# A change to a kernel

A Trainium2 kernel in raw Bass. Each change is traced through the code before it is run; then its result is given, and at the end why.

## The inputs

From the reference program:

~~~python
kernel_name = 'mk_sandwich_d2_jaxref_r8_407d20'
~~~

The reference program's inputs, by name, type and shape:

~~~text
L0_attn_z: float32 [16, 512, 128]
L0_attn_ln_scale: float32 [128]
L0_attn_ln_bias: float32 [128]
L0_attn_w_qkv: float32 [128, 384]
L0_attn_w_proj: float32 [128, 128]
L0_attn_b_proj: float32 [128]
L0_ffn_kernel: bfloat16 [128, 128]
L0_ffn_input_scale: float32 [1]
L0_ffn_kernel_scale: float32 [1]
L0_ffn_bias: bfloat16 [128]
L1_attn_W_in: float32 [512, 128]
L1_attn_conv_w: float32 [256, 1, 4]
L1_attn_conv_b: float32 [256]
L1_attn_W_gates: float32 [512, 256]
L1_attn_b_gates: float32 [512]
L1_attn_forget_base: float32 [256]
L1_attn_W_out: float32 [128, 256]
L1_attn_gamma1: float32 [128]
L1_attn_gamma2: float32 [128]
L1_attn_W_grow: float32 [512, 128]
L1_attn_W_shrink: float32 [128, 256]
L1_ffn_w_gate: float32 [128, 8]
L1_ffn_w_expert: float32 [128, 128]
L1_ffn_b_expert: float32 [128]
~~~

## The kernel

This version passes the check below. Parts that the changes do not touch are left out, as marked.

~~~python
from contextlib import ExitStack
import concourse.bass as bass
from concourse import mybir
ALU = mybir.AluOpType
ACT = mybir.ActivationFunctionType
AX_X = mybir.AxisListType.X
F32 = mybir.dt.float32
BF16 = mybir.dt.bfloat16
U32 = mybir.dt.uint32
P = 128
D = 128
EPS = 1e-5
TWO_ONES = 1.0 + 0x3F80 / 2.0 ** 23
def wait(eng, sem, value):
    if isinstance(value, int):
        if value > 0:
            eng.wait_ge(sem, value)
    else:
        eng.wait_ge(sem, value)
def wait_apart(eng, sem, value, past_wait):
    wait(eng, sem, value)
    if not isinstance(value, int):
        eng.sem_inc(past_wait, 1)
# ... lines 24 to 43 left out
def attention_phase(nc, ctx, sems, psum, x_in, x_all, w, consts, NB):
    C = x_in.shape[1] // P
# ... lines 46 to 52 left out
    KROWS = SPLIT * HD
    MROWS = 2
# ... lines 55 to 110 left out
    x_loaded, past_wait = sems["x_loaded"], sems["past_wait"]
# ... lines 112 to 118 left out
    def live(i, off):
        return not isinstance(i, int) or 0 <= i + off < NB
# ... lines 121 to 128 left out
    def tensor(pe, i, par, extra=None, steps=range(32)):
        def score_max(p, c):
# ... lines 131 to 137 left out
            for h in (1, 0):
                rows = slice(64 * h, 64 * h + KROWS)
                mm = nc.tensor.matmul(score_ps[c % 2][:, h, :], q_stack[bpar][rows, j, c * P:(c + 1) * P],
                                      k_stack[bpar][rows, j, :], start=True, stop=True)
            mm.then_inc(s["max_ps"], 1)
        def score_t(slot, g):
# ... lines 144 to 149 left out
            rows = slice(64 * h, 64 * h + KROWS + MROWS)
            nc.tensor.matmul(st_ps[h][:, :], k_stack[par][rows, p, c * P:(c + 1) * P],
                             q_stack[par][rows, p, :], start=True, stop=True).then_inc(s["st_ready"], 1)
# ... lines 153 to 333 left out
    def vector(dve, i, par, extra=None, steps=range(32)):
# ... lines 335 to 347 left out
        def split_max(half, b):
# ... lines 349 to 354 left out
            nc.vector.tensor_tensor(max_parts[:, :, :, 1], m, max_parts[:, :, :, 0], ALU.subtract)\
                .then_inc(s["max_split"], 1)
        def behind(u):
            q = s["quant_step"]
            b = i - 2
            if u == 0 and live(i, -2):
                wait(dve, q, 9 * b + 5)
                nc.vector.tensor_scalar(y_absmax[:, :], y_absmax[:, :], 464.0, 464.0, ALU.max, ALU.subtract)\
# ... lines 363 to 411 left out
            if u == 28 and live(i, -1):
                wait(dve, q, 9 * b + 3)
                wait(dve, s["yT_ps"], b)
                nc.vector.tensor_tensor(y_q[:, :, :].rearrange("p c d -> p (c d)"), y_sum[:, :], y_grid[:, :],
                                        ALU.subtract).then_inc(q, 1)
# ... lines 417 to 443 left out
    def per_token(x):
        return x.unsqueeze(2).to_broadcast([P, C, D])
    PARTS = ("z_res", "zn", "x1", "f_b", "y", "split", "x2", "x2_out")
    def pool(gp, i, par, extra=None, parts=PARTS):
        TT, TS = nc.gpsimd.tensor_tensor, nc.gpsimd.tensor_scalar
# ... lines 449 to 453 left out
        def split(n, parts, rest):
            b = i + 2
            wait_apart(gp, s[n + "_hi"], 2 * (b + 1), past_wait)
            TT(rest[:, :], rest[:, :], parts[:, 0, :], ALU.subtract).then_inc(s[n + "_lo"], 1)
# ... lines 458 to 460 left out
            TT(parts[:, 2, :], rest[:, :], parts[:, 1, :], ALU.subtract).then_inc(s[n + "_lo"], 1)
        if "z_res" in parts and live(i, -1):
# ... lines 463 to 465 left out
            TT(z_res[:, :, :], x_of(b), per_token(mean_rs[:, b, 0, :]), ALU.subtract).then_inc(q, 1)
            wait_apart(gp, q, at0 + 1, past_wait)
            TT(z_res[:, :, :], z_res[:, :, :], per_token(mean_rs[:, b, 1, :]), ALU.mult).then_inc(q, 1)
# ... lines 469 to 473 left out
        if "zn" in parts and live(i, 2):
# ... lines 475 to 492 left out
            TT(centred[:, :, :], x_of(b), per_token(mean_rs[:, b, 0, :]), ALU.subtract).then_inc(q, 1)
            wait_apart(gp, q, at0 + 9, past_wait)
            wait_apart(gp, s["znT_ps"], b, past_wait)
            TT(zn[:, :, :], centred[:, :, :], per_token(t(5)), ALU.mult).then_inc(s["zn_ready"], 1)
# ... lines 497 to 517 left out
        if "y" in parts and live(i, -1):
# ... lines 519 to 522 left out
            TT(att_c[:, :, :], x_of(b), per_token(mv_c[:, :, 0]), ALU.subtract).then_inc(q, 1)
# ... lines 524 to 527 left out
            TT(y_bf[:, :, :], att_c[:, :, :], per_token(t(1)), ALU.mult).then_inc(q, 1)
# ... lines 529 to 535 left out
        if "x2" in parts and live(i, -2):
# ... lines 537 to 542 left out
            TT(f_c[:, :, :], f_b[:, :, :], per_token(tiny_bf[:, 0, :]), ALU.subtract).then_inc(q, 1)
# ... lines 544 to 550 left out
        if "x2_out" in parts and live(i, -2):
# ... lines 552 to 554 left out
            TT(f_c[:, :, :], f_c[:, :, :], per_token(t(7)), ALU.mult).then_inc(q, 1)
# ... lines 556 to 607 left out
def hawk_moe_phase(nc, ctx, sems, psum, x_all, slots, padded, acc_y, spare, ahead, w, consts, out, NB, T):
    C = T // P
# ... lines 610 to 626 left out
    stats = {n: (sb(f"bn_{n}", [P, C, 6]), sb(f"mv_{n}", [P, C, 2])) for n in ("t", "x3", "y", "y_odd")}
# ... lines 628 to 647 left out
    names = ("stat_x2_raw stat_x2 root_x rs_x2_step xn_step xn_ready xT_ps xT_ready xc_ps xc_copied conv_init conv_step gate_ps gate_ready "
# ... lines 649 to 651 left out
             "stat_x3_raw stat_x3 rs_x3_step h4_ready h4T_ps h4T_ready y_ps y_ready stat_y_raw stat_y rs_y_step "
             "taps_set top_step exps_ready route_step count_step cum_ready place_step yc_ready yn_ready yn_part x4_ready").split()
    s = {n: ctx.enter_context(nc.semaphore("l1_" + n)) for n in names}
    past_wait = sems["past_wait"]
    def live(i, off):
        return not isinstance(i, int) or 0 <= i + off < NB
# ... lines 658 to 672 left out
        TT, TS = nc.gpsimd.tensor_tensor, nc.gpsimd.tensor_scalar
# ... lines 674 to 681 left out
    def normed_x(gp, b):
        TT = nc.gpsimd.tensor_tensor
        per_token = lambda x: x.unsqueeze(2).to_broadcast([P, C, D])
        rows = lambda x: x.rearrange("p (c d) -> p c d", c=C)
        wait_apart(gp, s["xT_ps"], b, past_wait)
        wait_apart(gp, s["root_x"], b + 1, past_wait)
        TT(rows(xn), rows(x_all[:, b, :]), per_token(mv_x2[:, b, :, 0]), ALU.subtract).then_inc(s["xn_step"], 1)
        wait_apart(gp, s["xn_step"], b + 1, past_wait)
        TT(rows(xn), rows(xn), per_token(rs_x2[:, 2, b, :]), ALU.mult).then_inc(s["xn_ready"], 1)
# ... lines 691 to 976 left out
            par = i % 2
            if live(i, 0):
                wait(act, s["gate_ps"], i + 1)
                wait(act, s["gh_ready"], 2 * (i - 1))
                A(gate_g[par], pair0[:, :, :], ACT.Gelu).then_inc(s["gate_ready"], 1)
        def residual(i):
            par = i % 2
            if live(i, -1):
                b = i - 1
                wait(act, s["rs_x2_step"], 4 * (b + 1))
                wait(act, s["t_ready"], b - 1)
                wait(act, s["xn2_ready"], b - 1)
                for c in range(C):
                    A(zx[(par + 1) & 1][:, c * D:(c + 1) * D], x_all[:, b, c * D:(c + 1) * D], ACT.Identity,
                      bias=rs_x2[:, 3, b, c:c + 1], scale=rs_x2[:, 1, b, c:c + 1])\
                        .then_inc(s["z3_ready"], 1)
        if drain:
            decay(NB)
            route_exps(NB)
            square(NB)
            gate_in(NB)
            one_minus(NB)
            root(NB)
            mean_square(NB)
            residual(NB)
            nc.scalar.preload_act_table_set("gelu_and_others")
            xn2_t(NB)
            grow_gelu(NB)
            mean_square(NB + 1)
            xn2_t(NB + 1)
            h4_t(NB)
            grow_gelu(NB + 1)
            route_exps(NB + 1)
            h4_t(NB + 1)
            route_exps(NB + 2)
            h4_t(NB + 2)
            route_exps(NB + 3)
        else:
            decay(i)
            route_exps(i)
            point(between, i, "alpha")
            mean_square(i)
            square(i)
            x_t(i)
            one_minus(i)
            root(i)
            point(between, i, "root")
            nc.scalar.preload_act_table_set("gelu_and_others")
            gate_in(i)
            point(between, i, "inp")
            xn2_t(i)
            convolved(i)
            point(between, i, "conv")
            grow_gelu(i)
            h4_t(i)
            gate(i)
            point(between, i, "gate")
            nc.scalar.preload_act_table_set("exp_and_others")
            residual(i)
    def vector(dve, i, par, between=None, drain=False):
        TT, TS, STT = nc.vector.tensor_tensor, nc.vector.tensor_scalar, nc.vector.scalar_tensor_tensor
        chunk = lambda x: (lambda c: x[:, c * D:(c + 1) * D])
        x_chunk = lambda b: (lambda c: x_all[:, b, c * D:(c + 1) * D])
        par1 = (par + 1) & 1
        def raw(which, name, src):
            raw_stats(nc, stats[which][0], src, s[f"stat_{name}_raw"], C)
        def aggregate(which, name, b):
            mean_var(nc, dve, *stats[which], s[f"stat_{name}_raw"], s[f"stat_{name}"], C, b, past_wait)
        def scaled(dst, src, mv, r, done):
            for c in range(C):
                TS(dst[:, c * D:(c + 1) * D], src(c), mv[:, c, 0:1], r[:, c:c + 1], ALU.subtract, ALU.mult)\
                    .then_inc(done, 1)
        def taps(which):
            q, at = s["conv_step"], (TAPS - 1) * i
            for tap in which:
                if tap == 0:
                    wait(dve, s["xc_copied"], i + 1)
                    wait(dve, s["conv_init"], 2 * i + 1)
                else:
                    wait(dve, q, at + tap)
# ... lines 1057 to 1063 stand in the diff
            nc.vector.tensor_reduce(top[:, 0, :].rearrange("p (n c) -> p n c", n=2), log_ps, AX_X, ALU.max)\
                .then_inc(q, 1)
        def below_largest(i):
            b, q = i - 4, s["top_step"]
            wait(dve, q, 2 * b + 1)
            wait(dve, s["route_step"], 5 * b)
            wait(dve, s["exps_ready"], b)
            TT(by_bank(shifted[:, :, :]), log_ps,
# ... lines 1072 to 1077 stand in the diff
                b = i - 4
                y, which = y_of(i)
                wait(dve, s["y_ps"], b + 1)
                if i > NB + 2:
                    largest(i)
                    below_largest(i)
                if i > NB + 1:
                    wait(dve, s["x4_ready"], b - 1)
                else:
                    wait(dve, s["yc_ready"], b)
                TT(y.rearrange("p (n c d) -> p n c d", n=2, c=2), y_ps,
                   consts["b_expert"][:, :].unsqueeze(1).unsqueeze(1).to_broadcast([P, 2, 2, D]), ALU.add).then_inc(s["y_ready"], 1)
                if i <= NB + 2:
                    largest(i)
                wait(dve, s["y_ready"], b + 1)
                raw(which, "y", chunk(y))
                if i <= NB + 2:
                    below_largest(i)
                    stats_y(i)
        def routed_out(i):
            b = i - 4
            y, which = y_of(i)
            wait(dve, s["rs_y_step"], 5 * (b + 1))
            scaled(y, chunk(y), stats[which][1], rs["y"][:, 2, :], s["yn_part"])
            wait(dve, s["yn_part"], C * (i - NB))
            TT(x_all[:, b, :], x_all[:, b, :], y, ALU.add).then_inc(s["x4_ready"], 1)
        def ranks(i):
            if live(i, -4):
                b = i - 4
                q, at = s["route_step"], 5 * b
                wait(dve, s["top_step"], 2 * (b + 1))
                STT(ranked[:, :, :], shifted[:, :, :], 0.0, consts["rev"][:, :, :], ALU.is_ge, ALU.mult).then_inc(q, 1)
                wait(dve, q, at + 1)
                nc.vector.tensor_reduce(top[:, 1, :], ranked[:, :, :], AX_X, ALU.max).then_inc(q, 1)
                wait(dve, q, at + 2)
                wait(dve, s["cum_ready"], b)
                wait(dve, s["place_step"], 3 * b)
                TT(chosen[:, :, :], consts["rev"][:, :, :], top[:, 1, :].unsqueeze(2).to_broadcast([P, C, E]),
                   ALU.is_equal).then_inc(q, 1)
        def sum_h(i):
            par = i % 2
            if live(i, -2):
                b = i - 2
                wait(dve, s["wout_ps"], b + 1)
                wait(dve, s["z3_ready"], C * (b + 1))
                TT(zx[par], zx[par], bank_o[:, :], ALU.add).then_inc(s["xh_ready"], 1)
        def sum_t(i):
            par1 = (i + 1) % 2
            if live(i, -3):
                b = i - 3
                wait(dve, s["shrink_ps"], b + 1)
                wait(dve, s["x3_ready"], b)
                TT(t, zx[par1], bank_y[:, :], ALU.add).then_inc(s["t_ready"], 1)
                wait(dve, s["t_ready"], b + 1)
                raw("t", "t", chunk(t))
        def stats_t(i):
            if live(i, -3):
                aggregate("t", "t", i - 3)
        def stats_ahead(i):
            if i in (5, 6):
                x2_stats(dve, EARLY + i - 5)
        def exps_sum(i):
            if live(i, -4):
                b = i - 4
                q, at = s["route_step"], 5 * b
                wait(dve, s["exps_ready"], b + 1)
                nc.vector.tensor_reduce(top[:, 2, :], exps[:, :, :], AX_X, ALU.add).then_inc(q, 1)
        def exps_inv(i):
            if live(i, -4):
                b = i - 4
                q, at = s["route_step"], 5 * b
                wait(dve, q, at + 4)
                wait(dve, s["rs_y_step"], 5 * b - 4)
                nc.vector.reciprocal(top[:, 3, :], top[:, 2, :]).then_inc(q, 1)
        def norm_t(i):
            if live(i, -3):
                b = i - 3
                wait(dve, s["rs_t_step"], 2 * (b + 1))
                scaled(t, chunk(t), stats["t"][1], rs["t"][:, 1, :], s["tn_ready"])
        def counts_of(i):
# ... lines 1158 to 1184 left out
        def place_sum(i):
            if live(i, -4):
# ... lines 1187 to 1194 left out
                wait(dve, s["rs_y_step"], 5 * b)
# ... lines 1196 to 1199 left out
        def norm_x3(i):
            if live(i, -3):
# ... lines 1202 to 1204 left out
                scaled(h4, x_chunk(b), stats["x3"][1], rs["x3"][:, 1, :], s["h4_ready"])
# ... lines 1206 to 1272 left out
            routed_out(NB + 2)
            routed(NB + 3)
            ranks(NB + 3)
            exps_sum(NB + 3)
            exps_inv(NB + 3)
            stats_y(NB + 3)
            place(NB + 3)
            place_sum(NB + 3)
            routed_out(NB + 3)
        else:
            routed(i)
            sum_h(i)
            point(between, i, "xh")
            sum_t(i)
            stats_t(i)
            ranks(i)
            stats_ahead(i)
            exps_sum(i)
            exps_inv(i)
            norm_t(i)
            counts_of(i)
            raw_x3(i)
            stats_x3(i)
            gated_in(i)
            point(between, i, "u")
            place(i)
            place_sum(i)
            first_tap(i)
            norm_x3(i)
            other_taps(i)
            point(between, i, "taps")
            scan(i)
            grow_mul(i)
            point(between, i, "grown")
    def pool(gp, i, par, between=None, drain=False):
        TT, TS = nc.gpsimd.tensor_tensor, nc.gpsimd.tensor_scalar
        half_neg = consts["pow"][:, 0, :]
        per_token = lambda x: x.unsqueeze(2).to_broadcast([P, C, D])
        rows = lambda x: x.rearrange("p (c d) -> p c d", c=C)
        def rsqrt(name, b):
            q, mv, r = s[f"rs_{name}_step"], stats[name][1], rs[name]
            wait_apart(gp, s[f"stat_{name}"], C * (b + 1), past_wait)
            TS(r[:, 0, :], mv[:, :, 1], EPS, None, ALU.add).then_inc(q, 1)
            wait_apart(gp, q, 2 * b + 1, past_wait)
            TT(r[:, 1, :], r[:, 0, :], half_neg, ALU.pow).then_inc(q, 1)
        def x4(b):
            wait_apart(gp, s["yn_ready"], b + 1, past_wait)
            TT(x_all[:, b, :], x_all[:, b, :], acc_y, ALU.add).then_inc(s["x4_ready"], 1)
        def x_normed(i):
            if live(i, 0) and i > 3:
                normed_x(gp, i)
        def x4_late(i):
            if live(i, -5) and i <= NB:
                x4(i - 5)
        def norm_h(i):
            par = i % 2
            if live(i, -2):
                b = i - 2
                q, r = s["rs_h_step"], rs["h"]
                wait_apart(gp, s["stat_h"], C * (b + 1), past_wait)
                TS(r[:, 0, :], h_sum[:, :], 1.0 / D, None, ALU.mult).then_inc(q, 1)
                wait_apart(gp, q, 2 * b + 1, past_wait)
                TT(r[:, 2, :], r[:, 0, :], half_neg, ALU.pow).then_inc(q, 1)
                wait_apart(gp, q, 2 * b + 2, past_wait)
                wait_apart(gp, s["xn2T_ps"], b, past_wait)
                TT(rows(xn2), rows(zx[par]), per_token(r[:, 2, :]), ALU.mult).then_inc(s["xn2_ready"], 1)
        def root_t(i):
            if live(i, -3):
                rsqrt("t", i - 3)
        def root_ahead(i):
            if live(i, 1) and i > 2:
                root_x(gp, i + 1)
        def x3_sum(i):
            if live(i, -3):
                b = i - 3
                wait_apart(gp, s["tn_ready"], C * (b + 1), past_wait)
                TT(x_all[:, b, :], x_all[:, b, :], t, ALU.add).then_inc(s["x3_ready"], 1)
        def roots_ahead(i):
            if live(i, 0) and i > 1:
                roots_z(gp, i)
# ... lines 1353 to 1358 stand in the diff
                q, at = s["rs_y_step"], 5 * b
                wait_apart(gp, s["route_step"], 5 * (b + 1), past_wait)
# ... lines 1361 to 1376 stand in the diff
                wait_apart(gp, s["place_step"], 3 * (b + 1), past_wait)
                wait_apart(gp, s["rs_y_step"], 5 * b + 4, past_wait)
                TT(rs["y"][:, 2, :], rs["y"][:, 1, :], top[:, 7, :], ALU.mult).then_inc(s["rs_y_step"], 1)
                if i > NB:
                    return
                wait_apart(gp, s["yc_ready"], b + 1, past_wait)
                wait_apart(gp, s["rs_y_step"], 5 * (b + 1), past_wait)
                TT(rows(acc_y), rows(acc_y), per_token(rs["y"][:, 2, :]), ALU.mult).then_inc(s["yn_ready"], 1)
                if i >= NB:
                    x4(b)
        def gate_mul(i):
            par = i % 2
            if live(i, -1):
                b = i - 1
                wait_apart(gp, s["h_ready"], 2 * (b + 1), past_wait)
                wait_apart(gp, s["gate_ready"], b + 1, past_wait)
                wait_apart(gp, s["wout_ps"], b, past_wait)
                for n in range(2):
                    TT(gh[:, n, :], h[:, n, :], gate_g[(par + 1) & 1][:, n, :], ALU.mult).then_inc(s["gh_ready"], 1)
        if drain:
            routed_root(NB - 1)
# ... lines 1398 to 1403 stand in the diff
            x3_sum(NB)
            routed_sum(NB)
            norm_h(NB + 1)
            root_x3(NB)
            root_t(NB + 1)
            x3_sum(NB + 1)
            root_x3(NB + 1)
            root_t(NB + 2)
            x3_sum(NB + 2)
            root_x3(NB + 2)
            routed_root(NB + 1)
            routed_sum(NB + 1)
            routed_root(NB + 2)
            routed_sum(NB + 2)
            routed_root(NB + 3)
            routed_sum(NB + 3)
        else:
            x_normed(i)
            routed_root(i - 1)
            norm_h(i)
            point(between, i, "xn2")
            root_t(i)
            root_ahead(i)
            x3_sum(i)
            routed_sum(i - 1)
            root_x3(i)
# ... lines 1430 to 1435 stand in the diff
        if u == 14:
            wait(pe, s["xn_ready"], 1)
            wait(pe, sems["max_read"], 32 * NB)
            for c in range(C):
                mm = nc.tensor.transpose(pair1[:, 0, c * P:(c + 1) * P], xn[:, c * P:(c + 1) * P], consts["ident"][:, :])
            mm.then_inc(s["xT_ps"], 1)
        if u == 17:
            wait(pe, s["xT_ready"], 1)
            wait(pe, s["taps_set"], 1)
        if 17 <= u < 17 + TAPS:
            tap = u - 17
            nc.tensor.matmul(pair0[:, 0, :], w["in_tap"][:, tap, :], xT_pad[:, tap:tap + T],
                             start=(tap == 0), stop=(tap == TAPS - 1))
        if u == 17 + TAPS:
            nc.tensor.matmul(pair0[:, 1, :], w["in"][:, 0, 3 * P:4 * P], xT, start=True, stop=True)\
                .then_inc(s["xc_ps"], 1)
        if u in (27, 28):
            n = u - 27
            mm = nc.tensor.matmul(pair1[:, n, :], w["in"][:, 0, n * P:(n + 1) * P], xT, start=True, stop=True)
            if n == 1:
                mm.then_inc(s["gate_ps"], 1)
    def early_scalar(act, u):
        A = nc.scalar.activation
        if u == 15:
            wait(act, s["xT_ps"], 1)
            A(xT, pair1[:, 0, :], ACT.Copy, scale=consts["gamma1"][:, 0:1]).then_inc(s["xT_ready"], 1)
        if u == 23:
            wait(act, s["xc_ps"], 1)
            A(xc_pad[:, TAPS - 1:], pair0[:, 1, :], ACT.Copy).then_inc(s["xc_copied"], 1)
        if u == 24:
            A(conv[0][:, 1, :], pair0[:, 1, :], ACT.Identity, bias=consts["conv_b"][:, 1:2],
              scale=consts["conv_w"][:, 1, TAPS - 1:TAPS]).then_inc(s["conv_init"], 1)
        if u == 25:
            A(conv[0][:, 0, :], pair0[:, 0, :], ACT.Identity, bias=consts["conv_b"][:, 0:1])\
                .then_inc(s["conv_init"], 1)
        if u == 31:
            wait(act, s["gate_ps"], 1)
            A(gate_g[0], pair1[:, :, :], ACT.Gelu).then_inc(s["gate_ready"], 1)
    def early_vector(dve, u):
        if u == 1:
            x2_stats(dve, 0)
        if 14 <= u < 13 + EARLY:
            x2_stats(dve, u - 13)
        if u == 13:
            nc.vector.tensor_tensor(w["in_tap"][:, :, :], w["in_tap"][:, :, :],
                                    w["in"][:, 0:1, 2 * P:3 * P].to_broadcast([P, 4, P]), ALU.mult)\
                .then_inc(s["taps_set"], 1)
        if u == 28:
            for tap in range(TAPS - 1):
                if tap == 0:
                    wait(dve, s["xc_copied"], 1)
                    wait(dve, s["conv_init"], 1)
                else:
                    wait(dve, s["conv_step"], tap)
                nc.vector.scalar_tensor_tensor(conv[0][:, 1, :], xc_pad[:, tap:tap + T], consts["conv_w"][:, 1, tap:tap + 1],
                                               conv[0][:, 1, :], ALU.mult, ALU.add).then_inc(s["conv_step"], 1)
    def early_pool(gp):
        root_x(gp, 0)
        normed_x(gp, 0)
    def ahead_pool(gp, b):
        root_x(gp, b)
        normed_x(gp, b)
    def first_half(eng):
        wait(eng, sems["pv_done"], 16 * (NB - 1))
    def all_free(eng):
        wait(eng, sems["pv_done"], 16 * NB)
        wait(eng, sems["max_read"], 32 * NB)
        wait(eng, sems["exp_done"], 64 * NB)
        wait(eng, sems["acc_read"], 2 * NB)
    def iterate(eng, step, between=None):
        for i in range(1, NB):
            step(eng, i, i % 2, between)
        step(eng, NB, NB % 2, drain=True)
    def store(sp, stored):
        with sp.Fori(0, NB) as b:
            wait_apart(sp, s["x4_ready"], b + 1, past_wait)
            sp.dma_start(out[b].rearrange("(c p) d -> p c d", p=P),
                         x_all[:, b, :].rearrange("p (c d) -> p c d", c=C)).then_inc(stored, 16)
        sp.wait_ge(stored, 16 * NB)
    return {"tensor": tensor, "scalar": scalar, "vector": vector, "pool": pool, "store": store,
            "first_half": first_half, "all_free": all_free, "iterate": iterate, "early_tensor": early_tensor, "early_scalar": early_scalar, "early_vector": early_vector, "early_pool": early_pool, "ahead_pool": ahead_pool, "roots_z": roots_z,
            "counts": counts, "xc_pad": xc_pad, "xT_pad": xT_pad}
def build(nc, a, out):
    x_in = a["z"]
    NB, T = x_in.shape[0], x_in.shape[1]
    C = T // P
    E = a["w_gate"].shape[1]
    with ExitStack() as ctx:
# ... lines 1524 to 1668 left out
        def _(dve):
# ... lines 1670 to 1684 left out
            TS(ffn_over, ffn_scaled, 464.0, 464.0, ALU.max, ALU.subtract).then_inc(dve_const, 1)
            TS(ffn_under, ffn_scaled, -464.0, 464.0, ALU.min, ALU.add).then_inc(dve_const, 1)
            dve.wait_ge(dve_const, 2)
            nc.vector.tensor_tensor(ffn_over, ffn_over, ffn_under, ALU.subtract)\
# ... lines 1689 to 1698 left out
            nc.vector.tensor_tensor(ffn_scaled, ffn_scaled, ffn_grid, ALU.subtract)\
# ... lines 1700 to 1831 left out
def layouts(i):
    import numpy as np
    D = 128
    qkv = np.asarray(i["L0_attn_w_qkv"]).reshape(D, 8, 2, 8, 3)
    a = {"z": i["L0_attn_z"]}
    for n, which in (("w_q", 0), ("w_k", 1)):
# ... lines 1838 to 1866 left out
~~~

## The check

Each version is built for the chip and then run in the instruction-level simulator with its race detector on. The run must end, and the outputs must be finite and agree with the reference within bounds. A version can fail by a data race, a semaphore race, a deadlock, NaN or inf, wrong values, a read of memory that it has not written, or a refusal by the build. The simulator fills memory that was never written with NaN and refuses most reads of bytes that still belong to an earlier tile.

## Change 1, to the kernel above

~~~diff
--- before.py
+++ after.py
@@ -1057,7 +1057,7 @@
                 STT(conv[par][:, 1, :], xc_pad[:, tap:tap + T], consts["conv_w"][:, 1, tap:tap + 1],
                     conv[par][:, 1, :], ALU.mult, ALU.add).then_inc(q, 1)
         def y_of(i):
-            return (acc_y, "y_odd") if i == NB + 2 else (y, "y")
+            return acc_y if i == NB + 2 else y, ("y", "y_odd")[i % 2]
         def largest(i):
             b, q = i - 4, s["top_step"]
             wait(dve, s["y_ps"], b + 1)
@@ -1072,6 +1072,7 @@
                by_bank(top[:, 0, :].unsqueeze(2)).to_broadcast([P, 2, 2, E]), ALU.subtract).then_inc(q, 1)
         def stats_y(i):
             if live(i, -4):
+                wait(dve, s["rs_y_step"], 5 * (i - 4) - 8)
                 aggregate(y_of(i)[1], "y", i - 4)
         def routed(i):
             if live(i, -4):
@@ -1353,6 +1354,12 @@
         def root_x3(i):
             if live(i, -3):
                 rsqrt("x3", i - 3)
+        def routed_mean(i):
+            if live(i, -4):
+                b = i - 4
+                wait_apart(gp, s["stat_y"], C * (b + 1), past_wait)
+                wait_apart(gp, s["x4_ready"], b, past_wait)
+                TT(rows(acc_y), rows(y), per_token(stats[("y", "y_odd")[i % 2]][1][:, :, 0]), ALU.subtract).then_inc(s["yc_ready"], 1)
         def routed_root(i):
             if live(i, -4):
                 b = i - 4
@@ -1361,16 +1368,12 @@
                 TT(top[:, 4, :], top[:, 3, :], top[:, 3, :], ALU.mult).then_inc(q, 1)
                 wait_apart(gp, q, at + 1, past_wait)
                 wait_apart(gp, s["stat_y"], C * (b + 1), past_wait)
-                var = stats["y_odd" if i == NB + 2 else "y"][1][:, :, 1]
+                var = stats[("y", "y_odd")[i % 2]][1][:, :, 1]
                 TT(top[:, 5, :], top[:, 4, :], var, ALU.mult).then_inc(q, 1)
                 wait_apart(gp, q, at + 2, past_wait)
                 TS(rs["y"][:, 0, :], top[:, 5, :], EPS, None, ALU.add).then_inc(q, 1)
                 wait_apart(gp, q, at + 3, past_wait)
                 TT(rs["y"][:, 1, :], rs["y"][:, 0, :], half_neg, ALU.pow).then_inc(q, 1)
-                if i > NB:
-                    return
-                wait_apart(gp, s["x4_ready"], b, past_wait)
-                TT(rows(acc_y), rows(y), per_token(stats["y"][1][:, :, 0]), ALU.subtract).then_inc(s["yc_ready"], 1)
         def routed_sum(i):
             if live(i, -4):
                 b = i - 4
@@ -1398,6 +1401,7 @@
             routed_sum(NB - 1)
             x4_late(NB)
             norm_h(NB)
+            routed_mean(NB)
             gate_mul(NB)
             routed_root(NB)
             root_t(NB)
@@ -1430,6 +1434,7 @@
             point(between, i, "x3")
             x4_late(i)
             roots_ahead(i)
+            routed_mean(i)
             gate_mul(i)
             point(between, i, "gh")
     def early_tensor(pe, u):
~~~

### Trace

1. Hunks in order.
   - `y_of`: the stats set (`bn_*`, `mv_*`) now alternates "y"/"y_odd" by `i % 2`; the data buffer choice (`acc_y` at NB+2, else `y`) is unchanged.
   - `stats_y`: adds a DVE wait on `rs_y_step` at `5 * (i - 4) - 8`.
   - `routed_mean`: a new Pool function. It waits on `stat_y` and `x4_ready`, reads `y` and the mean, writes `acc_y`, increments `yc_ready`.
   - `routed_root`: `var` comes from the parity set. The early return, the `x4_ready` wait and the `acc_y` write are removed.
   - Drain: `routed_mean(NB)` goes after `norm_h(NB)`. Steady loop: `routed_mean(i)` goes after `roots_ahead(i)`, before `gate_mul(i)`.

2. Does `return acc_y if i == NB + 2 else y, ("y", "y_odd")[i % 2]` parse as a pair? The conditional binds tighter than the comma, so it is (buffer, name). `iterate` gives Python integers, and both names are in `stats` with shapes [P,C,6] and [P,C,2]. The callers `routed`, `routed_out` and `stats_y` all take the name from it, so raw writes and aggregation for one i use one set. `routed_root(i)` and `routed_mean(i)` use the same `i % 2`. Closed.

3. Is the added wait value the right one? With b = i-4, `5b-8 = 5(b-2)+2`. In `routed_root` for block b-2, at = 5(b-2): the square gives at+1, and `TT(top[:, 5, :], top[:, 4, :], var, ...)` gives at+2. Pool waits for at+1 before that TT and for at+2 before the next instruction, so at+2 means the variance read finished. Block b-2 is the previous user of the same parity.
   - b=0 gives -8 and b=1 gives -3; `wait` skips both, and neither has an earlier user.
   - b=2 gives 2: block 0's variance read. b=3 gives 7: block 1's.
   - i=NB+3, b=NB-1, gives 5(NB-3)+2: block NB-3's.

   All `rs_y_step` increments shown are on Pool and are chained by waits. Closed by the at+2 increment.

4. Mean overwrite: the mean of block b-2 is read by `routed_mean` on Pool, which the wait of step 3 does not name. On DVE, `routed(i)` first does `wait(dve, s["yc_ready"], b)` for i <= NB+1. Count b means `routed_mean` finished for blocks 0..b-1, and this precedes `stats_y` in the same call.
   - i=NB+2 waits instead on `x4_ready` >= b-1 = NB-3. That needs x4 of block NB-4, which waits on `yn_ready`, itself produced behind `wait_apart(gp, s["yc_ready"], b + 1, past_wait)`. So the mean read of block NB-4 is over.
   - i=NB+3 shares its set with NB+1, whose mean is read on DVE by `routed_out(NB+1)`. `routed(NB+3)` waits for `x4_ready` at NB-2, and `routed_out` waits for its `yn_part` increments before its x4 TT. The call of `routed_out(NB+1)` is in left-out drain lines, but both NB+1 and NB+3 used "y" before as well, so the hunk gives this pair no new overlap.

5. The `bn_*` sets: `raw` of block b overwrites raw statistics of b-2, read only by the DVE aggregate of b-2. Up to i = NB+2, `stat_y` for b-2 reached Pool, whose `yc_ready` returned to DVE before the new raw; at NB+3 the `x4_ready` wait at NB-2 gives the order. The set that once carried every block but NB-2 now has a longer life. Closed.

6. Old `yc_ready` also implied that the variance and top rows of `routed_root` had been read, since it came last. Which DVE writes leaned on that?
   - `mv`: step 3's new wait.
   - `top[:, 3, :]`: `exps_inv` waits `rs_y_step` at 5b-4 = 5(b-1)+1, exactly the square's completion.
   - `top[:, 0]`, `top[:, 1]` and `top[:, 2]`: the printed Pool lines read rows 3, 4, 5 and 7 only.
   - `place_sum` keeps `wait(dve, s["rs_y_step"], 5 * b)`, the whole previous block.
   - `y`: its reader is `routed_mean`, which is what `yc_ready` now marks.

   No write shown is left without an order.

7. `acc_y` life. Pool order in iteration i: `routed_root(i-1)`, `routed_sum(i-1)`, `x4_late(i)` = x4(i-5), then `routed_mean(i)`. With i=6, b=2: `routed_sum(5)` multiplies `acc_y` for block 1, x4(1) adds it, and `routed_mean(6)` waits for `x4_ready` >= 2, that is x4(0) and x4(1) finished. The new write therefore follows the last read by a completion wait, not just queue order. Next, `routed_sum(6)` waits `yc_ready` >= 3 before its in-place multiply. First trip i=4, b=0: `x4_ready` at 0 is skipped, and the write now falls one iteration earlier than before. Other early users of `acc_y` are in left-out lines; `all_free` covers `acc_read`, but its call is not printed, and the write also follows `stat_y` of block 0.

8. Range of `routed_mean`: loop i = 4..NB-1 plus NB in the drain, giving blocks 0..NB-4 and NB-3 increments. The old guard `if i > NB: return` gave the same set. `routed(NB+1)` waits `yc_ready` >= NB-3: met. `routed_sum(NB)` waits yc at NB-3: met. At i=NB, `x4_late(NB)` precedes and supplies x4 of block NB-5, so `x4_ready` >= NB-4 is met. Then `routed_sum(NB)` calls x4 itself, as before. Blocks beyond NB go through `routed_out`.

9. Could the earlier Pool wait close a cycle? `routed_mean(i)` needs `stat_y` from DVE `routed(i)`, the first call of DVE iteration i. That needs `y_ps` b+1, `yc_ready` b from Pool iteration i-1, `exps_ready` b and `route_step` 5b from earlier blocks, plus rs 5b-8, which `routed_root(i-2)` increments at the start of Pool iteration i-1. None of these is made by Pool after `routed_mean(i)`, unless the unseen tensor order for `y_ps` needs `gate_mul(i)`. Now, Pool `norm_h(i)` stands earlier in the same iteration and waits for `stat_h` of block i-2. The printed `sum_h(i)` makes that block's h sum, after `routed(i)` on DVE. If `h_sum` is taken from that result, as `norm_h` scaling `zx[par]` indicates, then `routed(i)` had already got past its waits without `routed_mean(i)`. The new wait can hardly add a cycle.

10. Drain: `routed_mean(NB)` stands after `norm_h(NB)` too. `gate_mul(NB)` is now behind `stat_y` of NB-4; its `gh` serves block NB-1, used by DVE only at `sum_h(NB+1)`. `stats_y(NB+2)` needs `routed_root(NB)`, directly after `gate_mul(NB)`. `stats_y(NB+3)` needs `routed_root(NB+1)`; by then `routed_out(NB+2)` has waited for `rs_y_step` 5(NB-1), beyond it. The DVE order between `sum_h(NB)` and `routed(NB)` is left out; the remaining doubt lies there.

11. Operand legality of `routed_mean`: `y`, `acc_y` and `mv` were operands of the same removed Pool TT, viewed through the same `rows` and `per_token`, all in SBUF. Values: centred `y` times rs is unchanged arithmetic, only split earlier.

12. Weighing: the riskiest access is the aggregate overwriting `mv` while Pool may still read it. The variance is closed by `5 * (i - 4) - 8`, the mean by `yc_ready` b and `x4_ready` at NB+2. Counts of `yc_ready` and `x4_ready` match, and no cycle appears in the printed order. The forecast is a pass, with slight doubt over left-out drain lines and early `acc_y` users.

Verdict before the run: it passes the check (chance of passing: 88 in 100).

### Result

The version passed the check.

## Why change 1 passed

A near version failed with a data race:

~~~text
RaceCondition: Single-core race (core 0)
READ(mv_y) without proper synchronization with prior op WRITE(mv_y) which is DVE instruction #1562, but this READ is only synchronized with DVE instructions through #1553.
Prior Instruction I-6318 : DVE BNStatsAggregate wait:S[l1_stat_y_raw]>=8 out=[dt.float32@mv_y_set:[[8, 128], [1, 2]]] in=[dt.float32@bn_y_set:[[24, 128], [1, 6]]]  update:S[l1_stat_y]++1
Current Instruction I-2743 :  PL TensorTensor wait:S[l1_stat_y]>=4 out=[dt.float32@top_set+20:[[32, 128], [1, 4]]] in=[dt.float32@top_set+16:[[32, 128], [1, 4]], dt.float32@mv_y_set+1:[[8, 128], [2, 4]]] op=AluOpType.mult  update:S[l1_rs_y_step]++1
~~~

From that version to this one:

~~~diff
--- before.py
+++ after.py
@@ -1058,5 +1058,5 @@
                     conv[par][:, 1, :], ALU.mult, ALU.add).then_inc(q, 1)
         def y_of(i):
-            return (acc_y, "y_odd") if i == NB + 2 else (y, "y")
+            return acc_y if i == NB + 2 else y, ("y", "y_odd")[i % 2]
         def largest(i):
             b, q = i - 4, s["top_step"]
@@ -1073,4 +1073,5 @@
         def stats_y(i):
             if live(i, -4):
+                wait(dve, s["rs_y_step"], 5 * (i - 4) - 8)
                 aggregate(y_of(i)[1], "y", i - 4)
         def routed(i):
@@ -1359,5 +1360,5 @@
                 wait_apart(gp, s["stat_y"], C * (b + 1), past_wait)
                 wait_apart(gp, s["x4_ready"], b, past_wait)
-                TT(rows(acc_y), rows(y), per_token(stats["y"][1][:, :, 0]), ALU.subtract).then_inc(s["yc_ready"], 1)
+                TT(rows(acc_y), rows(y), per_token(stats[("y", "y_odd")[i % 2]][1][:, :, 0]), ALU.subtract).then_inc(s["yc_ready"], 1)
         def routed_root(i):
             if live(i, -4):
@@ -1368,5 +1369,5 @@
                 wait_apart(gp, q, at + 1, past_wait)
                 wait_apart(gp, s["stat_y"], C * (b + 1), past_wait)
-                var = stats["y_odd" if i == NB + 2 else "y"][1][:, :, 1]
+                var = stats[("y", "y_odd")[i % 2]][1][:, :, 1]
                 TT(top[:, 5, :], top[:, 4, :], var, ALU.mult).then_inc(q, 1)
                 wait_apart(gp, q, at + 2, past_wait)
~~~

The easiest break is block b's aggregate overwriting `mv` before Pool has read the variance. In the original kernel one `routed_root` call read the variance before the `acc_y` TT incremented `yc_ready`, so DVE's `wait(dve, s["yc_ready"], b)` covered both reads. Moving the mean into `routed_mean(i)`, ahead of `routed_root(i)` in Pool's next iteration, takes the variance out of that cover.

The near version has this move but one set for all ordinary blocks. Its message shows it: the TT reading `mv_y_set+1` into `top_set+20` (row 5) waits for `l1_stat_y` >= 4, which is block 0. The aggregate waiting for `l1_stat_y_raw` >= 8 is block 1, and it writes the same `mv_y` unordered.

With `("y", "y_odd")[i % 2]` in writer and both readers, block 1 writes the other set, and the latest earlier block on b's set is b-2. The added wait, `5 * (i - 4) - 8` = 5(b-2)+2, orders that variance read. Printed code already implies it. Up to i = NB+1, `yc_ready` b needs `routed_mean` of block b-1, whose `x4_ready` wait at b-1 needs x4 of block b-2, behind `rs_y_step` 5(b-1); at NB+2 and NB+3, DVE's own `x4_ready` wait at b-1 gives the same order. So parity decides. The rule, a buffer's next write ordered after all its reads, follows from the code; the message reports its breach, with the overwrite as the prior op of the late read.

The trace in hindsight. The forecast was right. Steps 2 to 4 decided it: one parity for writer and readers, then block b-2's variance and mean reads ordered before the overwrite.

Step 11 is false in "`y`, `acc_y` and `mv` were operands of the same removed Pool TT": that TT named only `stats["y"]`. For odd i, `mv_y_odd` is a new operand of it, though of equal shape and already read by Pool for the variance. Step 8 is wrong in "Blocks beyond NB": it is the trips beyond NB, with blocks NB-3 to NB-1, that go through `routed_out`.

Step 6 credits only the new wait for `mv`; the `x4_ready` chain gives the same order. Steps 4, 7, 9 and 10 leaned in part on left-out lines: the drain calls, early `acc_y` users, the source of `stat_h`, the order of `sum_h(NB)`. The pass settles these doubts for the check, not for the chip.

To carry over. When a change splits one function so that its completion signal fires before a later read of the same statistics, find which waits covered that read. With alternating sets, check that writer and every reader pick by the same index and that the reuse two blocks on is ordered.
